# A change to a kernel

A Trainium2 kernel in raw Bass. Each change is traced through the code before it is run; then its result is given, and at the end why.

## The inputs

From the reference program:

~~~python
kernel_name = 'mk_metaformer_d4_conv_nchw128_r4_93643e'
~~~

The reference program's inputs, by name, type and shape:

~~~text
x: float32 [8, 32, 16, 16]
L0_conv_Wq: float32 [32, 32]
L0_conv_bq: float32 [32]
L0_conv_Wk: float32 [32, 32]
L0_conv_bk: float32 [32]
L0_conv_Wv: float32 [32, 32]
L0_conv_bv: float32 [32]
L0_ffn_router_w: float32 [32, 8]
L0_ffn_router_b: float32 [8]
L0_ffn_expert_w: float32 [8, 32, 32]
L0_ffn_expert_b: float32 [8, 32]
L1_conv_W: float32 [32, 32, 3, 3]
L1_ffn_gate_w: float32 [16, 32]
L1_ffn_gate_b: float32 [16]
L1_ffn_weight1: float32 [16, 33, 128]
L1_ffn_weight2: float32 [16, 129, 32]
L2_conv_Wv: float32 [32, 32]
L2_conv_bv: float32 [32]
L2_conv_Wom: float32 [32, 108]
L2_conv_bom: float32 [108]
L2_conv_Wo: float32 [32, 32]
L2_conv_gamma: float32 [32]
L2_conv_beta: float32 [32]
L2_conv_Wc: float32 [32, 32]
L2_ffn_router_w: float32 [32, 8]
L2_ffn_router_b: float32 [8]
L2_ffn_expert_w: float32 [8, 32, 32]
L2_ffn_expert_b: float32 [8, 32]
L3_conv_Wk: float32 [32, 32]
L3_conv_bk: float32 [32]
L3_conv_Wq: float32 [32, 32]
L3_conv_bq: float32 [32]
L3_conv_Wv: float32 [32, 32]
L3_conv_bv: float32 [32]
L3_conv_Wu: float32 [32, 32]
L3_conv_bu: float32 [32]
L3_conv_pos_enc: float32 [4, 3969]
L3_ffn_gate_w: float32 [16, 32]
L3_ffn_gate_b: float32 [16]
L3_ffn_weight1: float32 [16, 33, 128]
L3_ffn_weight2: float32 [16, 129, 32]
~~~

## The kernel

This version passes the check below. Parts that the changes do not touch are left out, as marked.

~~~python
import concourse.bass as bass
from concourse import mybir
from contextlib import ExitStack
B, C, HH, WW = 8, 32, 16, 16
NPIX = HH * WW
P = 128
B4 = P // C
NBH = B // B4
NT = B * NPIX // P
F = NT * C
E8 = 8
E16, HID = 16, 128
HEADS, HC = 4, 8
G, CG, K9 = 4, 8, 9
NA, NR = 2, 9
GP = G // 2
PADW = HH + 2
KG = K9 * G
COLS = 2 * CG * NR
HYN = KG * NR
TRIO = 3 * GP * COLS
PRN = 3 * TRIO
# ... lines 23 to 31 left out
NORM_BANKS = (7, 3, 1, 5, 5, 5, 1, 5)
FILL_BN = 6
FILL_TAIL = 22
FILL_KEYS = (3, 3)
FILL_GATES = 11
# ... lines 37 to 50 stand in the diff
        out[name] = at
        at += n
    return out, at
# ... lines 54 to 66 stand in the diff
           ("gamma", 1), ("beta", 1), ("wc", 128),
           ("r1", 32), ("rb1", E8), ("ew1", B4 * 256), ("eb1", 512)]
WC, NWC = columns(WC_SPEC)
WD_SPEC = [("q1", 128), ("k1", 128), ("v1", 128), ("bq1", 1), ("bk1", 1), ("bv1", 32), ("u1", 128),
           ("bu1", 32), ("rel", 2 * HEADS * NPIX),
           ("gw1", 256), ("gb1", 1), ("w11", E16 * HID), ("w21", E16 * C), ("b21", E16)]
WD, NWD = columns(WD_SPEC)
def metaformer(nc, x_in, cst_in, wa_in, wb_in, wc_in, wd_in, out):
    fp32 = mybir.dt.float32
    ALU, ACT, AX = mybir.AluOpType, mybir.ActivationFunctionType, mybir.AxisListType
    with ExitStack() as ctx:
        widths = {}
        def sb(name, cols, parts=P):
            t = ctx.enter_context(nc.sbuf_tensor(name, [parts, cols], fp32))
            widths[name] = cols
            return t
        def view(t, col, dims, p0=0, n=P):
            if isinstance(t, tuple):
                t, first = t
                col = first + col
            if isinstance(t, Bank):
                t, col = psum, t.at + col
            w = t.shape[1]
            return bass.AP(t, p0 * w + col, [[w, n]] + [list(d) for d in dims])
        sem = lambda name: ctx.enter_context(nc.semaphore(name))
# ... lines 92 to 98 stand in the diff
        mx, nm, rs, den, e0 = (sb(n, 64) for n in ("mx", "nm", "rs", "den", "e0"))
        bqh = sb("bqh", HEADS)
        spare = sb("spare", 32)
# ... lines 102 to 110 stand in the diff
        ACC, D2 = sb("ACC", F), sb("D2", F)
        w2s, wsd = sb("w2s", 1), sb("wsd", 1)
        PB, MK, GX = sb("PB", NPIX), sb("MK", NPIX), sb("GX", NPIX)
        top8 = sb("top8", 8)
        GT = sb("GT", NPIX)
        HB, HT, PA = (QC, 0), (QC, F), (QC, 2 * F)
        OC = sb("OC", P, C)
        OB = sb("OB", B * C)
        c1, c2 = sb("c1", 4), sb("c2", 4)
# ... lines 120 to 126 stand in the diff
        HY = sb("HY", 2 * 2 * HYN)
        PRD = sb("PRD", 2 * PRN)
        SMT = sb("SMT", F)
# ... lines 130 to 135 stand in the diff
                self.at = 512 * i
            def __getitem__(self, key):
                rows, cols = key
                first = cols.start or 0
                return psum[rows, self.at + first:self.at + (512 if cols.stop is None else cols.stop)]
        bank = [Bank(i) for i in range(8)]
# ... lines 142 to 145 left out
        def cv(name, n, c=0, p0=0, np_=P):
            return cst[p0:p0 + np_, CST[name] + c:CST[name] + c + n]
        ident = cv("ident", 128)
        head_s = sem("head_loaded")
        x_in_s, cst_s, wa_s, wb_s, wc_s, wd_s, out_s = (
            sem(n) for n in ("x_loaded", "cst_loaded", "wa_loaded", "wb_loaded", "wc_loaded", "wd_loaded", "stored"))
        dve_chain, pool_set, km_clear = sem("dve_chain"), sem("pool_set"), sem("km_clear")
        x_turned, x_ready = sem("x_turned"), sem("x_ready")
        var_ready, sd_ready, xn_ready, xn_turned, xnc_ready = (
            sem(n) for n in ("var_ready", "sd_ready", "xn_ready", "xn_turned", "xnc_ready"))
        q_done, k_done, v_done, qc_ready, keys_ready, vt_ready, bqh_ready = (
            sem(n) for n in ("q_done", "k_done", "v_done", "qc_ready", "keys_ready", "vt_ready", "bqh_ready"))
        act_keys_ready = sem("act_keys_ready")
        scored, nm_ready, p_ready, pt_done, pts_ready, av_done = (
            sem(n) for n in ("scored", "nm_ready", "p_ready", "pt_done", "pts_ready", "av_done"))
        yg_ready, yg_turned = sem("yg_ready"), sem("yg_turned")
        kc_ready, vm_ready, scored3, nm3_ready, p3_ready, pt3_done, pts3_dve, pts3_act = (
            sem(n) for n in ("kc_ready", "vm_ready", "scored3", "nm3_ready", "p3_ready", "pt3_done", "pts3_dve", "pts3_act"))
        av3_done, yv_ready, yv_turned = (sem(n) for n in ("av3_done", "yv_ready", "yv_turned"))
        pad_asked, pad_ready = sem("pad_asked"), sem("pad_ready")
        att_ready, att_turned, attc_ready, u_done = (
            sem(n) for n in ("att_ready", "att_turned", "attc_ready", "u_done"))
        routed, gate_ready, ex_ready, expert_done, expert_used = (
            sem(n) for n in ("routed", "gate_ready", "ex_ready", "expert_done", "expert_used"))
        halved = sem("halved")
# ... lines 171 to 178 stand in the diff
        ec_logits, ec_max, ec_exp, g_ready, g_turned, gt_ready, pooled, pa_ready = (
            sem(n) for n in ("ec_logits", "ec_max", "ec_exp", "g_ready", "g_turned", "gt_ready", "pooled", "pa_ready"))
        h_done, h_ready, o_done, oc_ready, oc_turned, ob_ready, ec_out = (
            sem(n) for n in ("h_done", "h_ready", "o_done", "oc_ready", "oc_turned", "ob_ready", "ec_out"))
        om_done, om_used, val_done, val_used, lxa_ready, xw_ready, lxa_clear = (
            sem(n) for n in ("om_done", "om_used", "val_done", "val_used", "lxa_ready", "xw_ready", "lxa_clear"))
        def pointed(turn, b):
            return 3 * turn + (1 if b == 0 else 2 if b < B4 else 3)
        t_done, lxt_ready, sel_done, abs_done, hat_ready, dy_ready, hy_abs, hy_ready, hym_ready, prod_done, prod_used = (
            sem(n) for n in ("t_done", "lxt_ready", "sel_done", "abs_done", "hat_ready", "dy_ready", "hy_abs", "hy_ready",
                             "hym_ready", "prod_done", "prod_used"))
        paired = sem("paired")
        smp_ready, smp_turned, sc_ready, mean_done, mean_ready, sum_ready, sum_done, cen_ready, sq_ready, sq_done, bn_ready, dc_ready = (
            sem(n) for n in ("smp_ready", "smp_turned", "sc_ready", "mean_done", "mean_ready", "sum_ready", "sum_done", "cen_ready",
                             "sq_ready", "sq_done", "bn_ready", "dc_ready"))
# ... lines 194 to 199 stand in the diff
        @block.sync
        def _(sp):
            for bh in range(NBH):
                sp.dma_start(XC[:, bh * NPIX:(bh + 1) * NPIX],
# ... lines 204 to 211 stand in the diff
                sp.dma_start(out[bh * B4:(bh + 1) * B4].rearrange("b c y x -> (b c) (y x)"),
                             XC[:, bh * NPIX:(bh + 1) * NPIX]).then_inc(out_s, 16)
            sp.wait_ge(out_s, 16 * NBH)
        @block.gpsimd
        def _(pool):
            def ones_row(turn):
                pool.memset(view(PA, 0, [[1, F]], n=C), 0.0).then_inc(pa_set, 1)
# ... lines 219 to 227 stand in the diff
            by_trio = lambda t, col: view(t, col, [[NR, 3], [3 * NR, 3 * G], [1, NR]])
            by_point = lambda t, n: view(t, n * KG, [[3 * G, 3], [1, 3 * G], [0, NR]])
            def rows_off(turn, b):
                i = B * turn + b
                pool.wait_ge(lxa_ready, pointed(turn, b))
# ... lines 233 to 243 left out
            def pairs(turn, b, half):
                i = B * turn + b
                pool.wait_ge(prod_used, IMQ * i + 3 + half)
                first, second = (view(prd(i, half), t * TRIO, [[1, TRIO]]) for t in range(2))
                pool.tensor_tensor(second, second, first, ALU.add).then_inc(paired, 1)
            def last(turn, b, half):
                i = B * turn + b
                pool.wait_ge(prod_used, IMQ * i + 5 + half)
                pool.wait_ge(paired, 4 * i + 1 + half)
                second, third = (view(prd(i, half), t * TRIO, [[1, TRIO // GP]]) for t in (1, 2))
                pool.tensor_tensor(second, second, third, ALU.add).then_inc(paired, 1)
            def top2(turn):
                for s in range(NT // 2):
                    pool.wait_ge(expert_used, turn * 8 + s + 1)
                    first, last = (view(PR, (s % 3) * 512 + o, [[256, 2], [E8, C], [1, E8 // 2]]) for o in (0, E8 // 2))
                    pool.tensor_tensor(first, first, last, ALU.add).then_inc(halved, 1)
                    if s == 4:
                        pool.wait_ge(bias_ready, turn + 1)
# ... lines 262 to 291 stand in the diff
                for b in range(B):
                    if b + 1 < B:
                        rows_off(turn, b + 1)
                    pairs(turn, b, 0)
                    if b + 1 < B:
# ... lines 297 to 301 left out
            pool.memset(view(VM, 0, [[1, HEADS * F]]), 0.0).then_inc(km_clear, 1)
            top2(1)
            pool.wait_ge(scored3, 4 * GROUPS3)
            ones_row(1)
        @block.scalar
        def _(act):
            tables = [0]
# ... lines 309 to 331 stand in the diff
                act.wait_ge(km_clear, clear)
                act.wait_ge(k_done, clear)
                for bh in range(NBH):
                    for b4 in range(B4 - ACT_KEYS[clear - 1], B4):
                        act.activation(view(KM, (bh * B4 + b4) * NPIX, [[1, NPIX]], C * b4, C),
                                       view(bank[0], bh * NPIX, [[1, NPIX]], C * b4, C), ACT.Identity,
                                       bias=view(w, bias, [[1, 1]], C * b4, C)).then_inc(act_keys_ready, 1)
            def attend(first, steps):
                for s in range(first, first + steps + 4):
                    if s < first + steps:
                        act.wait_ge(nm_ready, s + 1)
                        for j in range(2):
                            u = 2 * (s - first) + j
                            at = (s % 3) * 512 + j * 256
                            ins = act.activation(SM[:, at:at + 256], SM[:, at:at + 256], ACT.Exp, scale=-1.0,
                                                 bias=nm[:, u:u + 1], accum_out=rs[:, u:u + 1])
                        ins.then_inc(p_ready, 1)
                    if s - 4 >= first and s % 4 == 3:
                        gr = s // 4 - 1
                        act.wait_ge(av_done, gr + 1)
                        act.activation(view(YG, (gr - first // 4) * NPIX, [[1, NPIX]]), bank[1 + 2 * (gr % 2)][:, 0:NPIX],
                                       ACT.Copy).then_inc(yg_ready, 1)
            def top2(turn):
# ... lines 355 to 359 left out
                act.activation(SQ[:, :], bank[7][:, :], ACT.Copy).then_inc(bias_ready, 1)
            def expert_choice(turn):
                act.wait_ge(ec_max, turn + 1)
                act.activation(PB[:, :], MK[:, :], ACT.Exp, bias=nm[:, 0:1], accum_out=rs[:, 0:1]).then_inc(ec_exp, 1)
                table(ACT.Gelu)
                act.wait_ge(g_turned, turn + 1)
                act.activation(GT[:, :], bank[2][:, 0:NPIX], ACT.Copy).then_inc(gt_ready, 1)
                act.wait_ge(pooled, turn + 1)
                act.wait_ge(pa_set, 2 * turn + 1)
                act.activation(view(PA, 0, [[1, B], [C, E16]], n=C), view(bank[3], 0, [[E16, B], [1, E16]], n=C),
                               ACT.Copy).then_inc(pa_ready, 1)
                act.wait_ge(h_done, turn + 1)
                act.activation(view(HB, 0, [[1, F]]), bank[4][:, :], ACT.Gelu).then_inc(h_ready, 1)
                act.wait_ge(h_turned, turn + 1)
                act.activation(view(HT, 0, [[1, F]]), bank[6][:, :], ACT.Copy).then_inc(ht_ready, 1)
            act.dma_start(cst[:, 0:HEAD], cst_in[:, 0:HEAD]).then_inc(head_s, 16)
# ... lines 376 to 380 left out
            act.activation(QC[:, 0:F], bank[1][:, :], ACT.Identity, bias=wa[:, WA["bq0"]:WA["bq0"] + 1]).then_inc(qc_ready, 1)
            keys(wa, WA["bk0"], 1)
            attend(0, 8)
            act.wait_ge(pad_asked, 1)
# ... lines 385 to 408 stand in the diff
            norm(3, "eps5", then=ACT.Exp)
            expert_choice(0)
            norm(4, "eps6")
            def points_out(i):
                act.wait_ge(t_done, i + 1)
                after(act, sel_done, 9 * (i - 1))
                act.activation(view(LXT, i % 2 * NPIX, [[1, NPIX]], n=LXW), bank[7][0:LXW, 0:NPIX],
                               ACT.Copy).then_inc(lxt_ready, 1)
            def rows_hat(i):
                hy = view(HY, i % 2 * 2 * HYN, [[1, 2 * HYN]])
                act.wait_ge(dy_ready, i + 1)
                act.activation(hy, hy, ACT.Abs).then_inc(hy_abs, 1)
                act.wait_ge(hy_abs, i + 1)
                act.activation(hy, hy, ACT.Relu, scale=-1.0, bias=cv("one", 1)).then_inc(hy_ready, 1)
            def hats(i, t):
# ... lines 424 to 426 left out
                for quad in range(3):
                    act.wait_ge(sel_done, 9 * i + 3 * t + quad + 1)
                    act.activation(view(HX, hx + quad * NPIX, [[1, NPIX]]), bank[4 + quad][:, 0:NPIX], ACT.Abs,
                                   bias=cv("mx", 1)).then_inc(abs_done, 1)
                act.wait_ge(abs_done, 9 * i + 3 * t + 3)
                act.activation(view(HX, hx, [[1, 3 * NPIX]]), view(HX, hx, [[1, 3 * NPIX]]), ACT.Relu, scale=-1.0,
                               bias=cv("one", 1)).then_inc(hat_ready, 1)
            def deform(turn, src, src_ready, count):
# ... lines 435 to 461 left out
                if turn == 0:
                    act.activation(YC[:, :], ACC[:, :], ACT.Relu, scale=c1[:, 2:3],
                                   bias=wc[:, WC["beta"]:WC["beta"] + 1]).then_inc(dc_ready, 1)
# ... lines 465 to 472 left out
            def heads(h):
                act.activation(QC[:, h * F:(h + 1) * F], bank[7][:, :], ACT.Identity, scale=cv("hm", 1, h),
                               bias=bqh[:, h:h + 1]).then_inc(qc_ready, 1)
            def probabilities(s):
                act.wait_ge(nm3_ready, s + 1)
                for j in range(2):
                    u, at = 2 * s + j, s % 6 * 512 + j * 256
                    ins = act.activation(view(SM3, at, [[1, 256]]), view(SM3, at, [[1, 256]]), ACT.Exp, scale=-1.0,
                                         bias=nm[:, u:u + 1], accum_out=rs[:, u:u + 1])
# ... lines 482 to 503 left out
        def _(dve):
            links = [0]
            def link(ins):
                links[0] += 1
                ins.then_inc(dve_chain, 1)
                dve.wait_ge(dve_chain, links[0])
# ... lines 510 to 513 left out
            def norm(n):
                half = NT // 2
                of = lambda t, bh: view(t, bh * NPIX, [[C, half], [1, C]])
                per_tile = lambda t, bh: view(t, bh * half, [[1, half], [0, C]])
                one = lambda t, bh: t[:, bh * half:(bh + 1) * half]
                steps = (lambda bh: dve.tensor_reduce(one(s16, bh), of(XT, bh), AX.X, ALU.add),
                         lambda bh: dve.tensor_scalar(one(mean, bh), one(s16, bh), 1.0 / C, None, ALU.mult),
                         lambda bh: dve.tensor_tensor(of(XN, bh), of(XT, bh), per_tile(mean, bh), ALU.subtract),
                         lambda bh: dve.tensor_tensor(of(SQ, bh), of(XN, bh), of(XN, bh), ALU.mult),
                         lambda bh: dve.tensor_reduce(one(var, bh), of(SQ, bh), AX.X, ALU.add))
                for k, step in enumerate(steps):
                    for bh in range(NBH):
                        if k:
                            dve.wait_ge(dve_chain, links[0] - 1)
                        ins = step(bh)
                        if k < len(steps) - 1:
                            links[0] += 1
                            ins.then_inc(dve_chain, 1)
                        else:
                            ins.then_inc(var_ready, 1)
                            if bh == 0:
                                dve.wait_ge(dve_chain, links[0])
                for bh in range(NBH):
                    dve.wait_ge(sd_ready, NBH * n + bh + 1)
                    link(dve.reciprocal(one(rstd, bh), one(sd, bh)))
                    dve.tensor_tensor(of(XN, bh), of(XN, bh), per_tile(rstd, bh), ALU.mult).then_inc(xn_ready, 1)
                dve.wait_ge(xn_ready, NBH * (n + 1))
# ... lines 541 to 571 left out
            def top2(turn, rb, w):
                by_e = lambda t: view(t, 0, [[E8, NT], [1, E8]])
                one = lambda t: view(t, 0, [[1, NT], [0, E8]])
# ... lines 575 to 614 left out
                link(dve.tensor_scalar(MK[:, :], bank[1][:, 0:NPIX], w[:, at["gb"]:at["gb"] + 1], None, ALU.add))
# ... lines 616 to 658 left out
            dve.wait_ge(wb_s, 16)
            link(dve.tensor_tensor(view(RINGS, 0, [[1, 288]]), wb[:, WB["wf"]:WB["wf"] + 288],
                                   wb[:, WB["wf"]:WB["wf"] + 288], ALU.mult))
            link(dve.tensor_reduce(w2s[:, :], view(RINGS, 0, [[1, 288]]), AX.X, ALU.add))
            link(dve.tensor_tensor(view(RINGS, 0, [[C, 9], [1, C]]), view(wb, WB["wf"], [[C, 9], [1, C]]),
                                   view(cst, CST["dtaps"], [[1, 9], [0, C]]), ALU.mult))
# ... lines 665 to 697 stand in the diff
            norm(4)
            dve.wait_ge(wc_s, 16)
            link(dve.tensor_tensor(view(base, 0, [[3 * KG, 2], [1, 3 * KG]]), view(cst, CST["geo"], [[3 * KG, 2], [1, 3 * KG]]),
                                   view(wc, WC["bom"], [[0, 2], [1, 3 * KG]]), ALU.add))
            def offsets(turn, n):
                half = n % 2
                bk, col, b, count = ((bank[4 + half], 0, 0, 1), (bank[half], 3 * KG, 1, B4 - 1), (bank[half], 0, B4, B4))[n // 2]
                dve.wait_ge(om_done, 6 * turn + n + 1)
                dve.tensor_tensor(view(OM, (2 * b + half) * KG, [[2 * B * KG, 3], [2 * KG, count], [1, KG]]),
                                  view(bk, col, [[KG, 3], [3 * KG, count], [1, KG]]),
                                  view(base, half * 3 * KG, [[KG, 3], [0, count], [1, KG]]), ALU.add).then_inc(om_used, 1)
                dve.wait_ge(om_used, 6 * turn + n + 1)
            def points(b, count):
# ... lines 711 to 718 left out
                dve.scalar_tensor_tensor(lxa[1], twelves(AM), BIG, twelves(LX), ALU.mult, ALU.add).then_inc(lxa_ready, 1)
            def values(turn, bh):
                dve.wait_ge(val_done, NBH * turn + bh + 1)
                dve.tensor_tensor(view(VB, bh * B4 * COLS, [[NR, VALS], [1, NR]]), view(bank[2], 0, [[1, VALS], [VALS, NR]]),
                                  view(wc, WC["bval"], [[1, VALS], [0, NR]]), ALU.add).then_inc(val_used, 1)
# ... lines 724 to 732 left out
            def sums(i, half, part):
                bh, b4 = divmod(i % B, B4)
                at = bh * NPIX + half * P + b4 * C
                if part == 2:
                    dve.wait_ge(paired, 4 * i + 3 + half)
                    ins = dve.tensor_reduce(view(SMT, at, [[1, C // 2]]),
                                            view(prd(i, half), TRIO, [[3 * NR, C // 2], [1, 3 * NR]]), AX.X, ALU.add)
                    if half:
                        ins.then_inc(smp_ready, 1)
                    return
                c = C // 2 + part * (C // 4)
                dve.wait_ge(prod_used, IMQ * i + 5 + half)
                dve.wait_ge(paired, 4 * i + 1 + half)
                dve.tensor_reduce(view(SMT, at + c, [[1, C // 4]]),
                                  view(prd(i, half), TRIO + c * 3 * NR, [[3 * NR, C // 4], [TRIO, 2], [1, 3 * NR]]), AX.XY,
                                  ALU.add)
# ... lines 749 to 814 left out
            def weights(s):
# ... lines 816 to 845 left out
        def _(pe):
            def turn4(dst, src, s):
                for g in range(4):
                    ins = pe.transpose(dst[:, g * P:(g + 1) * P], src[:, g * P:(g + 1) * P], ident)
                ins.then_inc(s, 1)
            def keep_warm(bk, count):
                for _ in range(count):
                    pe.matmul(bk[:, 0:P], ident, ident, start=True, stop=True)
            def norm(n):
                keep_warm(bank[NORM_BANKS[n]], FILL[n])
                for bh in range(NBH):
                    pe.wait_ge(xn_ready, NBH * n + bh + 1)
                    for half in range(2):
                        g = 2 * bh + half
                        ins = pe.transpose(bank[NORM_BANKS[n] if bh else 0][:, half * P:(half + 1) * P],
                                           XN[:, g * P:(g + 1) * P], ident)
                    ins.then_inc(xn_turned, 1)
            def w_(t, at, n=P, p0=0, np_=P):
                return t[p0:p0 + np_, at:at + n]
# ... lines 865 to 922 left out
            def top2(turn, w, at, nx):
# ... lines 924 to 928 left out
                for s in range(NT // 2):
                    after(pe, expert_used, 8 * turn + s - 3)
                    bk = bank[2 + s % 4]
# ... lines 932 to 944 left out
            def expert_choice(turn, w, at, nx):
# ... lines 946 to 965 left out
                for e in range(E16):
                    q, j = divmod(e, 4)
                    ins = pe.matmul(bank[4][C * j:C * (j + 1), q * HID:(q + 1) * HID], view(PA, e * C, [[1, C]], n=C + 1),
                                    w[0:C + 1, at["w1"] + e * HID:at["w1"] + (e + 1) * HID], start=True, stop=True,
                                    skip_group_check=True)
# ... lines 971 to 981 left out
                pe.transpose(bank[6][:, 0:C], OC[:, :], cst[0:C, CST["ident"]:CST["ident"] + C]).then_inc(oc_turned, 1)
# ... lines 983 to 996 left out
            pe.wait_ge(yg_ready, 2)
            for g in range(4):
                ins = pe.transpose(bank[0][:, g * P:(g + 1) * P], view(YG, g * P, [[1, P]]), ident)
            ins.then_inc(yg_turned, 1)
# ... lines 1001 to 1039 stand in the diff
            pe.wait_ge(wc_s, 16)
            def turn_points(turn, b):
                i = B * turn + b
                pe.wait_ge(lxa_ready, pointed(turn, b))
                after(pe, lxt_ready, i)
# ... lines 1045 to 1215 left out
def _constants(np):
    c = np.zeros((P, NCST), np.float32)
    def put(name, a):
        c[:, CST[name]:CST[name] + a.shape[1]] = a
# ... lines 1220 to 1222 left out
    ky, kx = pix // WW, pix % WW
    for half in range(2):
# ... lines 1225 to 1238 left out
    put("hm", (p[:, None] % C // HC == np.arange(HEADS)) * np.float32(HC ** -0.5))
    put("mx", -(p[:, None] % WW))
    row, col = p[:, None] % 32, np.arange(3 * P)[None]
    put("select", (row // 8 == col // P) & (row % 8 == col % P // WW) & (p[:, None] < LXW))
    put("yg", np.tile(np.arange(NR), (P, 1)))
# ... lines 1244 to 1256 stand in the diff
    def blocks(w):
        r = np.zeros((P, B4 * w.shape[1]), f)
        for b in range(B4):
            r[b * C:(b + 1) * C, b * w.shape[1]:(b + 1) * w.shape[1]] = w
        return r
    def rows(v):
        return np.tile(v.reshape(1, -1), (P, 1))
    def pack(spec, n, parts):
        out = np.zeros((P, n), f)
        for name, width in spec.items():
            v = parts[name]
            out[0:v.shape[0], width:width + v.shape[1]] = v
        return out
# ... lines 1270 to 1276 left out
    def ec(i):
        l = f"L{i}_ffn_"
        gw = np.zeros((P, NBH, B, E16), f)
        for b in range(B):
            gw[b % B4 * C:(b % B4 + 1) * C, b // B4, b] = a[l + "gate_w"].T
        gb = np.tile(a[l + "gate_b"], B).reshape(P, 1)
        w1 = a[l + "weight1"].transpose(1, 0, 2).reshape(C + 1, E16 * HID)
        w2 = a[l + "weight2"][:, :HID].transpose(1, 0, 2).reshape(HID, E16 * C)
        b2 = a[l + "weight2"][:, HID].T
        return gw.reshape(P, NBH * P), gb, w1, w2, b2
    col4 = lambda v: np.tile(v, B4).reshape(P, 1)
    wa = pack(WA, NWA, {"q0": blocks(a["L0_conv_Wq"].T), "k0": blocks(a["L0_conv_Wk"].T),
# ... lines 1289 to 1303 stand in the diff
    for g in range(G):
        bval[g, :, :, :, g % 2] = a["L2_conv_bv"].reshape(G, CG)[g]
        for b in range(B4):
            val[b, :, g, b, :, g % 2] = a["L2_conv_Wv"].reshape(C, G, CG)[:, g]
    wo = a["L2_conv_Wo"].reshape(GP, 2, CG, C).transpose(0, 2, 1, 3).reshape(C, C)
    r1, rb1, ew1, eb1 = top2(2)
    wc = pack(WC, NWC, {"om": blocks(a["L2_conv_Wom"][:, kinds]), "bom": rows(a["L2_conv_bom"][kinds]),
# ... lines 1311 to 1317 left out
    for half in range(2):
        q = half * P + p
        at = (pix[None] // WW - q[:, None] // WW + HH - 1) * span + pix[None] % WW - q[:, None] % WW + WW - 1
        rel[:, half] = a["L3_conv_pos_enc"][:, at].transpose(1, 0, 2)
    gw, gb, w1, w2, b2 = ec(3)
    wd = pack(WD, NWD, {"q1": blocks(a["L3_conv_Wq"].T), "k1": blocks(a["L3_conv_Wk"].T),
# ... lines 1324 to 1341 left out
~~~

## The check

Each version is built for the chip and then run in the instruction-level simulator with its race detector on. The run must end, and the outputs must be finite and agree with the reference within bounds. A version can fail by a data race, a semaphore race, a deadlock, NaN or inf, wrong values, a read of memory that it has not written, or a refusal by the build. The simulator fills memory that was never written with NaN and refuses most reads of bytes that still belong to an earlier tile.

## Change 1, to the kernel above

~~~diff
--- before.py
+++ after.py
@@ -37,14 +37,32 @@
 FILL, FILL_EC = (18, 23, 40, 20, 12, 22, 40, 22), 16
 GROUPS3 = 8
 ON_ACT = 2
-SHARED = 7
-D_TAPS, A_TAPS = (0, 2, 4, 6, 8), (1, 3, 5)
-TAPS = (0, 1, 2, SHARED, 4, 3, 6, 5, 8)
-UNITS = [(tap, j) for tap in TAPS for j in range(4)]
-ON_DVE = [tap in D_TAPS or (tap == SHARED and j < 2) for tap, j in UNITS]
-DVE_UNITS = sum(ON_DVE)
-ACT_UNITS = len(UNITS) - DVE_UNITS
-DRING, ARING = DVE_UNITS // 2, ACT_UNITS // 2
+ROWS = B * (HH + 1) - 1
+XRN = (ROWS + 2) * PADW
+SLOT = B * (HH + 1) * WW
+ON_ACT1 = (4, 4, 4, 4, 4, 4, 3, 3)
+IN_PAIRS = (2, 2, 2, 1, 1, 1, 1, 1)
+ONE, TWO, ABS = 4, 12, 7
+LINEAR_AT, SQUARE_AT, NORM_AT, D2_AT = 3, 11, 36, 22
+def distance_jobs():
+    act, one, two = [], [], []
+    for g in range(8):
+        taps = [(tap + g) % 9 for tap in range(9)]
+        on_act, on_dve = taps[:ON_ACT1[g]], taps[ON_ACT1[g]:]
+        act += [(g, (tap,)) for tap in on_act]
+        paired = 2 * IN_PAIRS[g]
+        two += [(g, tuple(on_dve[k:k + 2])) for k in range(0, paired, 2)]
+        one += [(g, (tap,)) for tap in on_dve[paired:]]
+    n, m = len(one) + len(two), len(two)
+    dve = [(two if 0 < k < n - 1 and k * m // (n - 2) > (k - 1) * m // (n - 2) else one).pop(0) for k in range(n)]
+    ends = []
+    for jobs, on_dve in ((dve, True), (act, False)):
+        t = 0
+        for k, (g, taps) in enumerate(jobs):
+            t += (TWO if len(taps) == 2 else ONE) if on_dve else ABS
+            ends.append((t, on_dve, k, g))
+    return dve, act, [job[1:] for job in sorted(ends)]
+DVE_JOBS, ACT_JOBS, PE_JOBS = distance_jobs()
 def columns(spec):
     at, out = 0, {}
     for name, n in spec:
@@ -54,13 +72,13 @@
 HEAD = 128 + 4
 CST_SPEC = [("ident", 128), ("one", 1), ("eps6", 1), ("eps5", 1), ("zero", 1),
             ("mask", 512), ("floor", 2), ("npad", 2), ("hm", HEADS), ("geo", 2 * 3 * KG), ("select", 3 * P), ("mx", 1), ("yg", NR),
-            ("rep1", 60), ("rep2", 60), ("nrep", 128), ("nhalf", 128), ("avg", 128),
+            ("rep1", 60), ("rep2", 60), ("nhalf", C), ("dsel", 3 * C), ("avg", 128),
             ("ecmask", B), ("keys", E8), ("dtaps", 9)]
 CST, NCST = columns(CST_SPEC)
 WA_SPEC = [("q0", 128), ("k0", 128), ("v0", 128), ("bq0", 1), ("bk0", 1), ("bv0", 32)]
 WA, NWA = columns(WA_SPEC)
 WB_SPEC = [("r0", 32), ("rb0", E8), ("ew0", B4 * 256), ("eb0", 512),
-           ("lw", 288), ("wf", 288), ("w9", 9 * 128),
+           ("lw", 72), ("wf", 288), ("w3", 3 * C),
            ("gw0", 256), ("gb0", 1), ("w10", E16 * HID), ("w20", E16 * C), ("b20", E16)]
 WB, NWB = columns(WB_SPEC)
 WC_SPEC = [("om", B4 * 3 * KG), ("bom", 3 * KG), ("val", G * VALS), ("bval", VALS), ("wo", 128),
@@ -92,7 +110,7 @@
         XT, XN, XNC, YC = sb("XT", F), sb("XN", F), sb("XNC", F), sb("YC", F)
         SQ = sb("SQ", F)
         XC = sb("XC", F)
-        cst, wa, wb, wc, wd = sb("cst", NCST), sb("wa", NWA), sb("wb", NWB), sb("wc", NWC), sb("wd", NWD)
+        cst, wa, wb, wc, wd = sb("cst", NCST), sb("wa", NWA), sb("wb", max(NWB, 2 * PRN)), sb("wc", NWC), sb("wd", NWD)
         s16, mean, var, sd, rstd = (sb(n, NT) for n in ("s16", "mean", "var", "sd", "rstd"))
         QC, VT = sb("QC", HEADS * F), sb("VT", F)
         SM = sb("SM", 3 * 512)
@@ -102,9 +120,7 @@
         LG, EX, KEY, S1, S2, GW = (sb(n, NT * E8) for n in ("LG", "EX", "KEY", "S1", "S2", "GW"))
         PR = sb("PR", 3 * 512)
         Y2 = sb("Y2", F)
-        XP, SQP = sb("XP", NBH * PADW * PADW), sb("SQP", NBH * PADW * PADW)
-        BX = sb("BX", NBH * PADW * WW)
-        RINGS = sb("RINGS", (DRING + ARING) * F)
+        RINGS = sb("RINGS", 18 * F)
         PTS, YG = (RINGS, 0), (RINGS, TURNED * 512)
         KM = (RINGS, TURNED * 512 + 10 * NPIX)
         SM3, VM = (RINGS, TURNED * 512), (RINGS, TURNED * 512 + 6 * 512)
@@ -120,7 +136,7 @@
         base = sb("base", 2 * 3 * KG)
         OM = sb("OM", 3 * B * 2 * KG)
         LX, LY, MM = ((OM, t * B * 2 * KG) for t in range(3))
-        AM = (BX, 0)
+        AM = sb("AM", B * 2 * KG)
         LXA = sb("LXA", B * 2 * LXW)
         VB = sb("VB", B * COLS)
         HX, LXT, XW = (RINGS, 0), (RINGS, 2 * HXN), (RINGS, 2 * HXN + 2 * NPIX)
@@ -130,6 +146,9 @@
         def prd(i, half):
             return (wb if i % 2 else PRD, half * PRN)
         KC, YV = (PRD, 0), (PRD, F)
+        XR, XS = (PRD, 0), (PRD, XRN)
+        DVE_RING = ((RINGS, 0), (RINGS, SLOT), (wd, 0))
+        ACT_RING = ((RINGS, 2 * SLOT), (RINGS, 3 * SLOT), (wd, SLOT))
         psum = ctx.enter_context(nc.psum_tensor("bank", [P, 8 * 512], fp32))
         class Bank:
             def __init__(self, i):
@@ -171,8 +190,8 @@
         pa_set, h_turned, ht_ready = sem("pa_set"), sem("h_turned"), sem("ht_ready")
         gw_ready, gw_turned, gwt_ready, bias_done, bias_ready, xt_biased = (
             sem(n) for n in ("gw_ready", "gw_turned", "gwt_ready", "bias_done", "bias_ready", "xt_biased"))
-        xp_ready, dsum_ready, box_ready, pool_chain, l2_done, d2_ready, l2_ready, lo_ready, lo_turned = (
-            sem(n) for n in ("xp_ready", "dsum_ready", "box_ready", "pool_chain", "l2_done", "d2_ready", "l2_ready",
+        xr_act, xr_dve, xs_loaded, linear_done, squared, l2_done, d2_ready, l2_ready, lo_ready, lo_turned = (
+            sem(n) for n in ("xr_act", "xr_dve", "xs_loaded", "linear_done", "squared", "l2_done", "d2_ready", "l2_ready",
                              "lo_ready", "lo_turned"))
         d_ready, d_used, a_ready, a_used = (
             sem(n) for n in ("d_ready", "d_used", "a_ready", "a_used"))
@@ -194,6 +213,14 @@
         bnv_ready, bsd_ready, yc_ready, wc_done = (sem(n) for n in ("bnv_ready", "bsd_ready", "yc_ready", "wc_done"))
         fin_turned, fin_ready = sem("fin_turned"), sem("fin_ready")
         block = ctx.enter_context(nc.Block())
+        def turned(n, bh):
+            return NBH * n + (NBH if n > 2 else 0) + bh + 1
+        images = lambda m, step, count: [[step * (HH + 1) * PADW, count], [PADW, HH], [1, WW]]
+        def xr_at(m, tap):
+            return (m * (HH + 1) + tap // 3) * PADW + tap % 3
+        def spread_out(eng_copy, bh, pair):
+            return eng_copy(view(XR, xr_at(4 * pair + bh, 4), images(0, 2, 2)),
+                            view(bank[(0, 1, 3, 4)[2 * bh + pair]], 0, [[NPIX, 2], [WW, HH], [1, WW]]))
         def after(eng, s, value):
             if not isinstance(value, int) or value > 0:
                 eng.wait_ge(s, value)
@@ -204,8 +231,14 @@
                              x_in[bh * B4:(bh + 1) * B4].rearrange("b c y x -> (b c) (y x)")).then_inc(x_in_s, 16)
             sp.dma_start(cst[:, HEAD:], cst_in[:, HEAD:]).then_inc(cst_s, 16)
             sp.dma_start(wa[:, :], wa_in).then_inc(wa_s, 16)
-            sp.dma_start(wb[:, :], wb_in).then_inc(wb_s, 16)
+            sp.dma_start(wb[:, 0:NWB], wb_in).then_inc(wb_s, 16)
             sp.dma_start(wc[:, :], wc_in).then_inc(wc_s, 16)
+            sp.wait_ge(xr_act, NBH)
+            sp.wait_ge(xr_dve, NBH)
+            for kx in range(3):
+                sp.dma_start(view(XS, 0, [[1, XRN - kx]], C * kx, C),
+                             view(XR, kx, [[1, XRN - kx]], C * kx, C)).then_inc(xs_loaded, 16)
+            sp.wait_ge(lo_ready, NBH)
             sp.dma_start(wd[:, :], wd_in).then_inc(wd_s, 16)
             for bh in range(NBH):
                 sp.wait_ge(fin_ready, bh + 1)
@@ -219,9 +252,7 @@
                 pool.wait_ge(pa_set, 2 * turn + 1)
                 pool.memset(view(PA, 0, [[1, F]], C, 1), 1.0).then_inc(pa_set, 1)
             pool.memset(view(KM, 0, [[1, B * NPIX]]), 0.0).then_inc(km_clear, 1)
-            pool.memset(XP[:, :], 0.0).then_inc(pool_set, 1)
-            pool.memset(SQP[:, :], 0.0).then_inc(pool_set, 1)
-            pool.wait_ge(pool_set, 2)
+            pool.memset(view(XR, 0, [[1, XRN]]), 0.0).then_inc(pool_set, 1)
             ones_row(0)
             pool.wait_ge(pa_set, 2)
             pool.memset(LXA[:, :], 0.0).then_inc(lxa_clear, 1)
@@ -262,30 +293,7 @@
                         pool.tensor_tensor(XT[:, :], XT[:, :], SQ[:, :], ALU.add).then_inc(xt_biased, 1)
             pool.wait_ge(pa_set, 2)
             top2(0)
-            links = [0]
-            def add(out, a, b, op=ALU.add):
-                links[0] += 1
-                pool.tensor_tensor(out, a, b, op).then_inc(pool_chain, 1)
-                pool.wait_ge(pool_chain, links[0])
-            def tap_of(tap):
-                return view(XP, tap // 3 * PADW + tap % 3, [[PADW * PADW, NBH], [PADW, HH], [1, WW]])
             pool.wait_ge(cst_s, 16)
-            pool.wait_ge(xp_ready, 1)
-            total = view(SQ, 0, [[NPIX, NBH], [WW, HH], [1, WW]])
-            add(total, tap_of(D_TAPS[0]), tap_of(D_TAPS[1]))
-            for tap in D_TAPS[2:-1]:
-                add(total, total, tap_of(tap))
-            pool.tensor_tensor(total, total, tap_of(D_TAPS[-1]), ALU.add).then_inc(dsum_ready, 1)
-            inner = lambda t: view(t, PADW + 1, [[PADW * PADW, NBH], [PADW, HH], [1, WW]])
-            add(inner(SQP), inner(XP), inner(XP), ALU.mult)
-            rows = lambda d: view(SQP, d, [[PADW * PADW, NBH], [PADW, PADW], [1, WW]])
-            across = view(BX, 0, [[PADW * WW, NBH], [WW, PADW], [1, WW]])
-            add(across, rows(0), rows(1))
-            add(across, across, rows(2))
-            down = lambda d: view(BX, d * WW, [[PADW * WW, NBH], [WW, HH], [1, WW]])
-            box = view(YC, 0, [[NPIX, NBH], [WW, HH], [1, WW]])
-            add(box, down(0), down(1))
-            pool.tensor_tensor(box, box, down(2), ALU.add).then_inc(box_ready, 1)
             for turn in range(2):
                 rows_off(turn, 0)
                 masked(turn, 0)
@@ -309,23 +317,19 @@
             def table(func):
                 act.activation(spare[:, tables[0]:tables[0] + 1], cv("one", 1), func)
                 tables[0] += 1
-            def norm(n, eps, padded=False, then=None):
+            def deviations(n, eps):
                 table(ACT.Sqrt)
                 for bh in range(NBH):
                     act.wait_ge(var_ready, NBH * n + bh + 1)
                     act.activation(sd[:, 8 * bh:8 * bh + 8], var[:, 8 * bh:8 * bh + 8], ACT.Sqrt, scale=1.0 / C,
                                    bias=cv(eps, 1)).then_inc(sd_ready, 1)
-                if padded:
-                    act.wait_ge(pool_set, 2)
+            def norm(n, eps, then=None):
+                deviations(n, eps)
                 for bh in range(NBH):
-                    act.wait_ge(xn_turned, NBH * n + bh + 1)
-                    src = bank[NORM_BANKS[n] if bh else 0]
-                    if padded:
-                        ins = act.activation(view(XP, bh * PADW * PADW + PADW + 1, [[PADW, HH], [1, WW]]),
-                                             view(src, 0, [[WW, HH], [1, WW]]), ACT.Copy)
-                    else:
-                        ins = act.activation(XNC[:, bh * NPIX:(bh + 1) * NPIX], src[:, 0:NPIX], ACT.Copy)
-                ins.then_inc(xp_ready if padded else xnc_ready, 1)
+                    act.wait_ge(xn_turned, turned(n, bh))
+                    ins = act.activation(XNC[:, bh * NPIX:(bh + 1) * NPIX],
+                                         bank[NORM_BANKS[n] if bh else 0][:, 0:NPIX], ACT.Copy)
+                ins.then_inc(xnc_ready, 1)
                 if then is not None:
                     table(then)
             def keys(w, bias, clear):
@@ -385,24 +389,29 @@
             act.activation(e0[:, 0:NT], den[:, 0:NT], ACT.Exp).then_inc(pad_ready, 1)
             norm(1, "eps5", then=ACT.Exp)
             top2(0)
-            norm(2, "eps6", padded=True)
+            deviations(2, "eps6")
             act.wait_ge(wb_s, 16)
-            act.wait_ge(xp_ready, 1)
-            def distances(i):
-                k = 0
-                for n, (tap, j) in enumerate(UNITS):
-                    if ON_DVE[n]:
-                        continue
-                    after(act, a_used, ACT_UNITS * i + k + 1 - ARING)
-                    slot = (DRING + k % ARING) * F
-                    w_at = WB["lw"] + i * len(UNITS) + 4 * tap + j
-                    act.activation(view(RINGS, slot, [[NPIX, NBH], [WW, HH], [1, WW]]),
-                                   view(XP, tap // 3 * PADW + tap % 3, [[PADW * PADW, NBH], [PADW, HH], [1, WW]]),
-                                   ACT.Abs, scale=-1.0, bias=view(wb, w_at, [[1, 1]])).then_inc(a_ready, 1)
-                    k += 1
-            distances(0)
-            with act.Fori(1, 8) as i:
-                distances(i)
+            act.wait_ge(pool_set, 1)
+            def distance(k, first, step, count):
+                g, (tap,) = ACT_JOBS[k]
+                return act.activation(view(ACT_RING[k % len(ACT_RING)], first * (HH + 1) * WW,
+                                           [[step * (HH + 1) * WW, count], [WW, HH], [1, WW]]),
+                                      view(XR, xr_at(first, tap), images(0, step, count)), ACT.Abs, scale=-1.0,
+                                      bias=view(wb, WB["lw"] + 9 * g + tap, [[1, 1]]))
+            for bh in range(NBH):
+                act.wait_ge(xn_turned, NBH * 2 + 2 * bh + 1)
+                spread_out(lambda o, i: act.activation(o, i, ACT.Copy), bh, 0).then_inc(xr_act, 1)
+                act.wait_ge(xr_act, bh + 1)
+                act.wait_ge(xr_dve, bh + 1)
+                ins = distance(0, bh, 2, B4)
+            ins.then_inc(a_ready, 1)
+            for k in range(1, len(ACT_JOBS)):
+                after(act, a_used, k + 1 - len(ACT_RING))
+                distance(k, 0, 1, B).then_inc(a_ready, 1)
+                if k == SQUARE_AT:
+                    act.wait_ge(linear_done, 1)
+                    act.activation(view(XS, 0, [[1, XRN - 2]], n=3 * C), view(XS, 0, [[1, XRN - 2]], n=3 * C),
+                                   ACT.Square).then_inc(squared, 1)
             table(ACT.Sqrt)
             act.wait_ge(d2_ready, 1)
             act.activation(D2[:, :], D2[:, :], ACT.Sqrt).then_inc(l2_ready, 1)
@@ -665,33 +674,48 @@
             link(dve.tensor_reduce(wsd[:, :], view(RINGS, 0, [[1, 288]]), AX.X, ALU.add))
             top2(0, WB["rb0"], wb)
             norm(2)
-            dve.wait_ge(xp_ready, 1)
-            def maxima(i):
-                k = 0
-                for n, (tap, j) in enumerate(UNITS):
-                    if not ON_DVE[n]:
-                        continue
-                    after(dve, d_used, DVE_UNITS * i + k + 1 - DRING)
-                    w_at = WB["lw"] + i * len(UNITS) + 4 * tap + j
-                    dve.tensor_scalar(view(RINGS, (k % DRING) * F, [[NPIX, NBH], [WW, HH], [1, WW]]),
-                                      view(XP, tap // 3 * PADW + tap % 3, [[PADW * PADW, NBH], [PADW, HH], [1, WW]]),
-                                      view(wb, w_at, [[1, 1]]), None, ALU.max).then_inc(d_ready, 1)
-                    k += 1
-            maxima(0)
-            with dve.Fori(1, 8) as i:
-                maxima(i)
-            dve.wait_ge(l2_done, 1)
-            link(dve.tensor_scalar(D2[:, :], bank[5][:, :], -2.0, w2s[:, 0:1], ALU.mult, ALU.add))
-            dve.tensor_scalar(D2[:, :], D2[:, :], 1e-12, None, ALU.max).then_inc(d2_ready, 1)
+            dve.wait_ge(pool_set, 1)
+            def larger(k, first, step, count):
+                g, (tap,) = DVE_JOBS[k]
+                return dve.tensor_scalar(view(DVE_RING[k % len(DVE_RING)], first * (HH + 1) * WW,
+                                              [[step * (HH + 1) * WW, count], [WW, HH], [1, WW]]),
+                                         view(XR, xr_at(first, tap), images(0, step, count)),
+                                         view(wb, WB["lw"] + 9 * g + tap, [[1, 1]]), None, ALU.max)
+            def two_larger(k):
+                g, taps = DVE_JOBS[k]
+                out = view(DVE_RING[k % len(DVE_RING)], 0, [[WW, ROWS], [1, WW]])
+                x = [view(XR, xr_at(0, tap), [[PADW, ROWS], [1, WW]]) for tap in taps]
+                w = [view(wb, WB["lw"] + 9 * g + tap, [[1, 1]]) for tap in taps]
+                link(dve.tensor_scalar(out, x[0], w[0], None, ALU.max))
+                return dve.scalar_tensor_tensor(out, x[1], w[1], out, ALU.max, ALU.add)
+            for bh in range(NBH):
+                dve.wait_ge(xn_turned, NBH * 2 + 2 * bh + 2)
+                spread_out(dve.tensor_copy, bh, 1).then_inc(xr_dve, 1)
+                dve.wait_ge(xr_dve, bh + 1)
+                dve.wait_ge(xr_act, bh + 1)
+                ins = larger(0, bh, 2, B4)
+            ins.then_inc(d_ready, 1)
+            for k in range(1, len(DVE_JOBS)):
+                after(dve, d_used, k + 1 - len(DVE_RING))
+                if len(DVE_JOBS[k][1]) == 2:
+                    two_larger(k).then_inc(d_ready, 1)
+                else:
+                    larger(k, 0, 1, B).then_inc(d_ready, 1)
+                if k == D2_AT:
+                    dve.wait_ge(l2_done, 1)
+                    link(dve.tensor_scalar(D2[:, :], bank[5][:, :], -2.0, w2s[:, 0:1], ALU.mult, ALU.add))
+                    dve.tensor_scalar(D2[:, :], D2[:, :], 1e-12, None, ALU.max).then_inc(d2_ready, 1)
             dve.wait_ge(l2_ready, 1)
-            dve.wait_ge(d_used, 8 * DVE_UNITS)
-            dve.wait_ge(a_used, 8 * ACT_UNITS)
-            link(dve.scalar_tensor_tensor(ACC[:, :], bank[2][:, :], wsd[:, 0:1], D2[:, :], ALU.subtract, ALU.subtract))
-            dve.scalar_tensor_tensor(ACC[:, :], ACC[:, :], -1.0, D2[:, :], ALU.mult, ALU.subtract).then_inc(lo_ready, 1)
-            dve.wait_ge(lo_turned, 1)
-            for g in range(4):
-                ins = dve.tensor_tensor(view(XT, g * P, [[C, B4], [1, C]]), view(XT, g * P, [[C, B4], [1, C]]),
-                                        view(bank[0], g * P, [[1, B4], [B4, C]]), ALU.add)
+            dve.wait_ge(d_used, len(DVE_JOBS))
+            dve.wait_ge(a_used, len(ACT_JOBS))
+            for bh in range(NBH):
+                half = lambda t: t[:, bh * NPIX:(bh + 1) * NPIX]
+                link(dve.scalar_tensor_tensor(half(ACC), half(bank[2]), wsd[:, 0:1], half(D2), ALU.subtract, ALU.subtract))
+                dve.scalar_tensor_tensor(half(ACC), half(ACC), -1.0, half(D2), ALU.mult, ALU.subtract).then_inc(lo_ready, 1)
+            for bh in range(NBH):
+                dve.wait_ge(lo_turned, bh + 1)
+                ins = dve.tensor_tensor(XT[:, bh * NPIX:(bh + 1) * NPIX], XT[:, bh * NPIX:(bh + 1) * NPIX],
+                                        bank[(0, 6)[bh]][:, 0:NPIX], ALU.add)
             link(ins)
             norm(3)
             expert_choice(0, wb, {"gb": WB["gb0"], "b2": WB["b20"]})
@@ -1001,39 +1025,55 @@
             norm(1)
             pe.wait_ge(wb_s, 16)
             top2(0, wb, {"r": WB["r0"], "eb": WB["eb0"], "ew": WB["ew0"]}, 2)
-            norm(2)
-            pe.wait_ge(xp_ready, 1)
-            def tap_of(t, tap):
-                return view(t, tap // 3 * PADW + tap % 3, [[PADW * PADW, NBH], [PADW, HH], [1, WW]])
-            def sums(i):
-                kd = ka = 0
-                for n, (tap, j) in enumerate(UNITS):
-                    if ON_DVE[n]:
-                        pe.wait_ge(d_ready, DVE_UNITS * i + kd + 1)
-                        slot, rep, used = (kd % DRING) * F, "rep2", d_used
-                        kd += 1
-                    else:
-                        pe.wait_ge(a_ready, ACT_UNITS * i + ka + 1)
-                        slot, rep, used = (DRING + ka % ARING) * F, "rep1", a_used
-                        ka += 1
-                    pe.matmul(bank[2][32 * j:32 * j + 32, :], cv(rep, 32, 28 - 4 * i), RINGS[:, slot:slot + F],
-                              start=(i == 0 and tap == TAPS[0]), stop=(i == 7 and tap == TAPS[-1]),
-                              skip_group_check=True).then_inc(used, 1)
-            def dot(tap):
-                pe.matmul(bank[5][:, :], w_(wb, WB["w9"] + tap * P), tap_of(XP, tap), start=(tap == 0), stop=False)
-            for i, dots in enumerate(((0,), (1, 2), (3,), (4,), (5, 6), (7,), (8,), ())):
-                sums(i)
-                for tap in dots:
-                    dot(tap)
-                if i == 6:
-                    pe.wait_ge(box_ready, 1)
-                    pe.matmul(bank[5][:, :], cv("nhalf", P), YC[:, :], start=False, stop=True).then_inc(l2_done, 1)
-                    pe.wait_ge(dsum_ready, 1)
-                    pe.matmul(bank[2][:, :], cv("nrep", P), SQ[:, :], start=False, stop=False, skip_group_check=True)
-                    pe.matmul(bank[2][0:64, :], cv("nrep", 64), tap_of(XP, SHARED), start=False, stop=False,
-                              skip_group_check=True)
-            pe.wait_ge(lo_ready, 1)
-            turn4(bank[0], ACC, lo_turned)
+            keep_warm(bank[3], FILL[2])
+            for bh in range(NBH):
+                pe.wait_ge(xn_ready, NBH * 2 + bh + 1)
+                for pair in range(2):
+                    for j in range(2):
+                        for half in range(2):
+                            t = 8 * bh + 4 * half + 2 * pair + j
+                            for copy in range(4):
+                                ins = pe.matmul(view(bank[(0, 1, 3, 4)[2 * bh + pair]], j * NPIX + half * P, [[1, P]],
+                                                     C * copy, C), XN[:, t * C:(t + 1) * C], ident, start=True, stop=True,
+                                                skip_group_check=True)
+                    ins.then_inc(xn_turned, 1)
+            pairs_of = lambda t, at, j: view(t, at + 2 * j * (HH + 1) * WW, [[(HH + 1) * WW, 2], [1, NPIX]])
+            def sum_over(weights, ky, j, bk, **flags):
+                return pe.matmul(bk[32 * j:32 * j + 32, :], weights,
+                                 view(XS, xr_at(2 * j, 3 * ky), images(0, 1, 2), n=3 * C), skip_group_check=True, **flags)
+            for n, (on_dve, k, g) in enumerate(PE_JOBS):
+                if on_dve:
+                    pe.wait_ge(d_ready, k + 1)
+                    slot, rep, used = DVE_RING[k % len(DVE_RING)], "rep2", d_used
+                else:
+                    pe.wait_ge(a_ready, k + 1)
+                    slot, rep, used = ACT_RING[k % len(ACT_RING)], "rep1", a_used
+                for j in range(B4):
+                    ins = pe.matmul(bank[2][32 * j:32 * j + 32, :], cv(rep, 32, 28 - 4 * g), pairs_of(slot, 0, j),
+                                    start=(n == 0), stop=(n == len(PE_JOBS) - 1), skip_group_check=True)
+                ins.then_inc(used, 1)
+                if n == LINEAR_AT:
+                    pe.wait_ge(xs_loaded, 16 * 3)
+                    for ky in range(3):
+                        for j in range(B4):
+                            sum_over(wb[0:3 * C, WB["w3"] + C * ky:WB["w3"] + C * (ky + 1)], ky, j, bank[5],
+                                     start=(ky == 0), stop=False)
+                    for ky in range(3):
+                        for j in range(B4):
+                            ins = sum_over(cv("dsel", C, C * ky, np_=3 * C), ky, j, bank[2], start=False, stop=False)
+                    ins.then_inc(linear_done, 1)
+                if n == NORM_AT:
+                    pe.wait_ge(squared, 1)
+                    for ky in range(3):
+                        for j in range(B4):
+                            ins = sum_over(cv("nhalf", C, np_=3 * C), ky, j, bank[5], start=False, stop=(ky == 2))
+                    ins.then_inc(l2_done, 1)
+            for bh in range(NBH):
+                pe.wait_ge(lo_ready, bh + 1)
+                for half in range(2):
+                    g = 2 * bh + half
+                    ins = pe.transpose(bank[(0, 6)[bh]][:, half * P:(half + 1) * P], ACC[:, g * P:(g + 1) * P], ident)
+                ins.then_inc(lo_turned, 1)
             norm(3)
             expert_choice(0, wb, {"gw": WB["gw0"], "w1": WB["w10"], "w2": WB["w20"]}, 3)
             norm(4)
@@ -1244,13 +1284,16 @@
     rep = p[:, None] // C == np.arange(60) - 28
     put("rep1", rep)
     put("rep2", 2.0 * rep)
-    put("nrep", -1.0 * (p[:, None] // C == p[None] % B4))
-    put("nhalf", -0.5 * (p[:, None] // C == p[None] % B4))
+    put("nhalf", np.full((P, C), -0.5))
+    on_dve = np.zeros((8, 9))
+    for g, taps in DVE_JOBS:
+        on_dve[g, list(taps)] = 1
+    ky, kx, f = np.arange(3)[None, :, None], np.minimum(p // C, 2)[:, None, None], np.arange(C)[None, None]
+    put("dsel", -on_dve[f // 4, 3 * ky + kx].reshape(P, 3 * C))
     put("avg", (p[:, None] % C == p[None] % C) / (B * NPIX))
     put("ecmask", p[:, None] // E16 == np.arange(B))
     put("keys", np.tile(E8 - np.arange(E8), (P, 1)))
-    dt = np.array([[ON_DVE[UNITS.index((t, j))] for t in range(9)] for j in range(4)])
-    put("dtaps", dt[p // 32])
+    put("dtaps", on_dve[p % C // 4])
     return c
 def _layouts(np, a):
     f = np.float32
@@ -1289,15 +1332,12 @@
                         "v0": blocks(a["L0_conv_Wv"].T), "bq0": col4(a["L0_conv_bq"]), "bk0": col4(a["L0_conv_bk"]),
                         "bv0": rows(a["L0_conv_bv"])})
     w = a["L1_conv_W"].reshape(C, C, 9)
-    lw = w.reshape(4, 8, C, 9).transpose(2, 1, 3, 0).reshape(C, 288)
-    wf = np.repeat(w.transpose(0, 2, 1).reshape(C, 288), B4, axis=0)
-    w9 = np.zeros((B4, C, 9, C, B4), f)
-    for b in range(B4):
-        w9[b, :, :, :, b] = w.transpose(1, 2, 0)
+    lw = w.reshape(8, 4, C, 9).transpose(1, 2, 0, 3).reshape(P, 72)
+    wf = np.tile(w.transpose(0, 2, 1).reshape(C, 288), (B4, 1))
+    w3 = w.reshape(C, C, 3, 3).transpose(3, 1, 2, 0).reshape(3 * C, 3 * C)
     r0, rb0, ew0, eb0 = top2(0)
     gw, gb, w1, w2, b2 = ec(1)
-    wb = pack(WB, NWB, {"r0": r0, "rb0": rb0, "ew0": ew0, "eb0": eb0, "lw": np.tile(lw, (B4, 1)), "wf": wf,
-                        "w9": w9.reshape(P, 9 * P), "gw0": gw, "gb0": gb, "w10": w1, "w20": w2, "b20": b2})
+    wb = pack(WB, NWB, {"r0": r0, "rb0": rb0, "ew0": ew0, "eb0": eb0, "lw": lw, "wf": wf, "w3": w3, "gw0": gw, "gb0": gb, "w10": w1, "w20": w2, "b20": b2})
     kinds = np.array([[g * 3 * K9 + (2 * k + t if t < 2 else 2 * K9 + k) for k in range(K9) for g in range(G)]
                       for t in range(3)]).reshape(-1)
     val, bval = np.zeros((B4, C, G, B4, CG, 2), f), np.zeros((G, 32, B4, CG, 2), f)
~~~

### Trace

1. Hunks in order.
- Constants: `ROWS`=135, `XRN`=137*18=2466, `SLOT`=2176, job lists.
- Specs: `nhalf` is 32 wide, `dsel` is new, `nrep` is gone, `lw` is 72, `w3` replaces `w9`.
- Buffers: `wb` becomes max(NWB, 2*PRN). `XP`, `SQP` and `BX` go. `AM` is its own tensor. `XR`/`XS` lie in PRD, and the rings lie in RINGS and wd.
- Semaphores: `xr_act`, `xr_dve`, `xs_loaded`, `linear_done`, `squared`.
- sync: the XS copies, and a late wd load.
- pool: clears XR; the box sums go.
- scalar and vector: new distance loops, halved output.
- tensor: transposed copies in banks 0, 1, 3, 4, fillers in bank 3, sums in 2 and 5, output in 0 and 6.
- Host tables are repacked.

2. Do the buffers fit? Old DVE_UNITS was 22 and ACT_UNITS 14, so the rings were 11+7=18 slots of 512, and RINGS stays 9216. Four SLOTs are 8704. NWD is 5459, above 4352. PRD is 5184, above 2*2466=4932. NWB is 1576+456+2833=4865, so `wb` is 5184, exactly what `prd(odd, 1)` reaches. `AM` takes 576 columns, as many as `BX` freed, so the total shrinks.

3. Job lists. ACT has 30 jobs. DVE has 42 taps: 11 pairs and 20 singles, 31 jobs. Twos are chosen for k in 1..29 with k*11//29 rising, exactly 11 of them, so neither pop hits an empty list. Job 0 is a single, as `larger(0, ...)` needs. PE has 61 jobs.

4. Can the mid-loop waits close a cycle? LINEAR_AT=3 precedes ACT's wait after k=11. At n=36 the PE order is near cost 125, about ACT k=17, beyond the Square. DVE k=22 ends at 15*4+8*12=156, with 22 ACT jobs before it, so n=44. PE therefore reaches n=36 without anything after DVE's wait for `l2_done`. Ring waits are `k+1-3`, so job k-3 is released before its slot is rewritten. No cycle.

5. Counts of `xn_turned`. Norms 0 and 1 give 4, and norm 2 gives 5..8. ACT waits 5 and 7, DVE 6 and 8, matching pair order. `turned(3,0)` = 6+2+0+1 = 9. The counts agree.

6. Geometry. Image 4bh+2pair+j goes to m=4pair+2j+bh, so m=2*b4+bh. PE quadrant j reads m=2j and 2j+1, giving partition 32*b4 and columns bh*256. That is the layout the output transposes expect. The last image's last row reads XR row 136, inside 137. A paired job writes 135 rows, gap rows included, and reads cleared rows. Pool clears all XRN, and both writers wait `pool_set`.

7. XS. Copies are XRN-kx long at partition 32*kx. The last sum reads index 136*18+15=2463, and the Square covers 2464. sync waits both `xr_act` and `xr_dve` at 2, PE waits 48, Square waits `linear_done`, and the norm sum waits `squared`. Each write and read is ordered.

8. Algebra. `lw` has row q*32+c and column 9g+tap, with f=4g+q; `rep` maps p//32 to 4g+p//32. |x-w| = 2max-x-w: `rep2`, `dsel` = -on_dve[f//4], and `wsd` from `dtaps` by p%C//4. `w3` row kx*32+c, column ky*32+f matches. D2 is -2*(xw - x²/2)+w². Values hold.

9. PSUM flags. `start=(n == 0)` clears each quadrant of bank 2 once. Bank 5 starts at ky 0 for each j. The PSUM page of the Trainium skill makes clearing per bank and quadrant, so interleaving j is sound.

10. wd: sync waits `lo_ready` at 2, raised after every `d_used` and `a_used`, so the load follows all ring readers. The output transposes use banks 0 and 6, with DVE reading one while PE fills the other. norm(3)'s filler in bank 5 follows DVE's read of it through `lo_ready`.

11. The filler before the new copies: `keep_warm(bank[3], FILL[2])`, 40 matmuls, comes before `pe.wait_ge(xn_ready, NBH * 2 + bh + 1)`. The old norm(2) filled bank 1. What holds bank 3 just then? The preceding top2 uses `bk = bank[2 + s % 4]` for s=0..7: bank 3 at s=1 and s=5. Its guard is `after(pe, expert_used, 8 * turn + s - 3)`. At s=7 PE has waited for 4, so only steps 0..3 are known consumed. Step 5's product in bank 3 is known consumed at `expert_used` 6.

12. Does anything else order it? PE's later wait, `xn_ready`, stands after the fillers. The tail of top2 is left out, so a wait there cannot be excluded. The printed table puts both norms that follow top2 (2 and 6) at bank 1, outside 2..5, which fits a tail without such a wait. With none, a filler with start=True overwrites columns 0..127 of bank 3 while DVE may still read step 5. The PSUM page also makes a TensorE write beside a VectorE read of one bank and quadrant a collision. Banks 0, 1, 3 and 4 in the real copies are safe, since `xn_ready` follows DVE's top2.

13. Weighing: rings, maps, counts and job order all close. The one access with no printed order is the bank 3 filler against DVE's read of expert step 5. It would be met before any distance job. The forecast is a data race on PSUM, with doubt because the end of PE's top2 is not printed.

Verdict before the run: it fails with a data race (chance of passing: 46 in 100).

### Result

The version failed with a data race.

~~~text
PsumBankConflict: PSUM bank conflict (core 0): DVE READ(bank) and the earlier PE WRITE(bank) both use PSUM bank 3, partitions 0-31, and nothing orders them: the earlier instruction is PE instruction #174 and engine DVE is only synchronized with PE instructions through #159.
Prior Instruction I-3125 :  PE Matmult out=[dt.float32@bank_set+1536:[[4096, 128], [1, 128]]] in=[dt.float32@cst_set:[[1663, 128], [1, 128]], dt.float32@cst_set:[[1663, 128], [1, 128]]] start_tensor_calc=True stop_tensor_calc=True tile_size=(128, 128) tile_position=(0, 0) 
Current Instruction I-1509 : DVE TensorTensor wait:S[expert_done]>=6 out=[dt.float32@PR_set+1024:[[1536, 128], [1, 512]]] in=[dt.float32@bank_set+1536:[[4096, 128], [1, 512]], dt.float32@GW_set+72:[[128, 128], [32, 2], [0, 32], [1, 8]]] op=AluOpType.mult  update:S[expert_used]++1
~~~

## Trying a fix

Step 11 found this fault. DVE's `expert_done` >= 6 instruction reads expert step 5 at `bank_set+1536`, bank 3, while PE instruction #174, the `ident` filler, writes there; DVE is synchronized only through #159. A repair needs a bank outside top2's 2..5; bank 1 is what the old `norm(2)` filled.

~~~diff
--- before.py
+++ after.py
@@ -1026,5 +1026,5 @@
             pe.wait_ge(wb_s, 16)
             top2(0, wb, {"r": WB["r0"], "eb": WB["eb0"], "ew": WB["ew0"]}, 2)
-            keep_warm(bank[3], FILL[2])
+            keep_warm(bank[1], FILL[2])
             for bh in range(NBH):
                 pe.wait_ge(xn_ready, NBH * 2 + bh + 1)
~~~

The passing kernel filled bank 1 at this same point, after the same top2, so its earlier readers were already ordered there. The new copies into bank 1 come later in PE's own queue and follow `xn_ready`; each starts its own group and overwrites the filler. No count or buffer size changes. The remaining risk is a second fault behind this one, in the distance rings, the XS copies or the repacked tables, none of which the failed run shows to be sound. Chance of passing: 80 in 100.

The patched version passed the check.

The run confirms that bank 1 is free for the 40 fillers at that point and that nothing hidden behind the race fails in the simulator; the patched version was not run on a chip. The patch cures the fault: the fillers no longer touch a bank that DVE may be reading. It adds no wait and gives up no part of the change. A bank outside 2..5 was not the only possible repair, though: a PE wait for `expert_used` at 6 before the fillers would also put them behind step 5's read in bank 3. That bank 1's earlier readers are ordered was inferred from the passing kernel, since PE's top2 is partly left out.

## Why change 1 failed

The rule is in the message and the PSUM page of the Trainium skill: a TensorE write and a VectorE read of one bank and quadrant must not overlap, whatever columns they touch. PE's queue order does not order PE behind DVE.

Before the change the filler went to `bank[NORM_BANKS[n]]`, which is bank 1 for `norm(2)` and lies outside the experts' banks 2 to 5. The real copies into banks 3 and 4 may stay, since each half waits for `xn_ready`, which DVE raises after its own top2.

On a chip (not run) the overlap could raise the collision error and spoil the read, and a filler landing first would overwrite part of step 5's product.

The trace in hindsight. Steps 11 and 12 decided it, and both hold: the filler's bank, and a guard of 4 where step 5's read needs 6. The job counts 30 and 31, the widths 4865 and 5184, the order of job 36 and the `xn_turned` values recount as written.

Step 12 rested on left-out lines, the tail of PE's top2, and on norm 6 following the second top2, whose call is not printed. The failing run settles the first: nothing there orders PE behind step 5's read. The steps on rings, XS copies, algebra and PSUM flags are borne out by the patched version, which keeps those lines, in the simulator only.

To carry over. When a TensorE write, even a filler whose result nobody reads, is moved to another PSUM bank, check the last readers of that bank against the semaphore values that PE has actually waited for before that write. A wait that stands after the write does not guard it.
